# A change to a kernel

A Trainium2 kernel in Tile. Each change is traced through the code before it is run; then its result is given, and at the end why.

## The inputs

The reference program's inputs, by name, type and shape:

~~~text
L0_attn_x: float32 [32, 256, 128]
L0_attn_Wkqv: float32 [16, 128, 264]
L0_attn_bkqv: float32 [16, 264]
L0_attn_Wp: float32 [128, 128]
L0_attn_bp: float32 [128]
L0_ffn_gate_w: float32 [16, 128]
L0_ffn_e_bias: float32 [16]
L0_ffn_gate_proj: float32 [16, 64, 128]
L0_ffn_up_proj: float32 [16, 64, 128]
L0_ffn_down_proj: float32 [16, 128, 64]
L0_ffn_shared_gate_w: float32 [64, 128]
L0_ffn_shared_up_w: float32 [64, 128]
L0_ffn_shared_down_w: float32 [128, 64]
L1_attn_wq: float32 [128, 128]
L1_attn_wk: float32 [128, 128]
L1_attn_wv: float32 [128, 128]
L1_attn_wo: float32 [128, 128]
L1_ffn_w1: float32 [128, 512]
L1_ffn_b1: float32 [512]
L1_ffn_w2: float32 [512, 128]
L1_ffn_b2: float32 [128]
~~~

## The kernel

This version passes the check below. Parts that the changes do not touch are left out, as marked.

~~~python
import math
from contextlib import ExitStack
import concourse.bass as bass
import concourse.tile as tile
from concourse import mybir
from concourse._compat import with_exitstack
from concourse.masks import make_identity
F32 = mybir.dt.float32
BF16 = mybir.dt.bfloat16
AF = mybir.ActivationFunctionType
ALU = mybir.AluOpType
AX = mybir.AxisListType
PSUM = bass.MemoryType.PSUM
P = 128
B, N, D = 32, 256, 128
T = B * N
TG = 4
GT = TG * P
NG = T // GT
QUAD = 4
EPS = 1e-5
H = 16
DH = D // H
ROWS = 32
HG = P // ROWS
NHG = H // HG
# ... lines 27 to 32 left out
class Net:
    def __init__(self, ctx, tc, w, out):
        self.tc, self.nc, self.w, self.out = tc, tc.nc, w, out
        nc = self.nc
        self.const = const = ctx.enter_context(tc.tile_pool(name="const", bufs=1))
        self.ident = const.tile([P, P], F32, name="ident")
        make_identity(nc, self.ident)
        self.eps = const.tile([P, 1], F32, name="eps")
        nc.gpsimd.memset(self.eps, EPS)
        self.xg = []
        x = w["x"]
        for g in range(NG):
            t = const.tile([P, TG, D], F32, name=f"x{g}")
            eng = nc.sync if g % 2 == 0 else nc.gpsimd
            eng.dma_start(out=t, in_=x[g * GT : (g + 1) * GT, :].rearrange("(t p) d -> p t d", p=P))
            self.xg.append(t)
# ... lines 49 to 58 left out
    def stats(self, pool, quad):
        nc = self.nc
        n = QUAD * TG
        mv = pool.tile([P, n, 2], F32, tag="mv", name=f"mv{quad}")
        for i in range(n):
            st = pool.tile([P, nc.vector.BN_STATS_DIM], F32, tag="st", bufs=4, name=f"st{quad}_{i}")
            nc.vector.bn_stats(st, self.xg[quad * QUAD + i // TG][:, i % TG, :])
            nc.vector.bn_aggr(mv[:, i, :], st)
        rstd = pool.tile([P, n], F32, tag="rstd", name=f"rstd{quad}")
        nc.scalar.activation(rstd, mv[:, :, 1], AF.Sqrt, bias=self.eps)
        nc.vector.reciprocal(rstd, rstd)
        return mv, rstd
    def normed(self, pool, psum, tag, g, mv, rstd, bufs=2):
        nc = self.nc
        xn = pool.tile([P, TG, D], F32, tag="xn", bufs=2, name=f"xn{g}")
        for t in range(TG):
            i = (g % QUAD) * TG + t
            nc.vector.tensor_scalar(
                xn[:, t, :], self.xg[g][:, t, :], mv[:, i, 0:1], rstd[:, i : i + 1], ALU.subtract, ALU.mult
            )
        ps = psum.tile([P, GT], F32, tag=tag, name=f"xnT_ps{g}")
        for t in range(TG):
            nc.tensor.transpose(ps[:, t * P : (t + 1) * P], xn[:, t, :], self.ident)
        xT = pool.tile([P, GT], F32, tag="xT", bufs=bufs, name=f"xT{g}")
        nc.scalar.copy(xT, ps)
        return xT
    def add_transposed(self, pool, psum, tag, g, yT):
        nc = self.nc
        ps = psum.tile([P, TG, D], F32, tag=tag, name=f"y_ps{g}")
        for t in range(TG):
            nc.tensor.transpose(ps[:, t, :], yT[:, t * P : (t + 1) * P], self.ident)
        nc.vector.tensor_add(self.xg[g], ps, self.xg[g])
    def value_tiles(self, pool, n):
        nc = self.nc
        tiles = []
        for i in range(2):
            va = pool.tile([P, n, H, ROWS], F32, name=f"va{i}")
            nc.gpsimd.memset(va, 0.0)
            nc.gpsimd.memset(va[:, :, :, DH : DH + 1], 1.0)
            tiles.append(va)
        return tiles
    def causal_attention(self, prep):
        nc, tc = self.nc, self.tc
        scale = 1.0 / math.sqrt(D)
        with (
            tc.tile_pool(name="a0w", bufs=1) as wp,
            tc.tile_pool(name="a0", bufs=2) as pool,
            tc.tile_pool(name="a0ps", bufs=2, space=PSUM) as psum,
        ):
            w_v = wp.tile([P, D], F32, name="w_v")
            m_all = wp.tile([P, H, D], F32, name="m_all")
            m_bias = wp.tile([P, H], F32, name="m_bias")
            c_w = wp.tile([P, H], F32, name="c_w")
# ... lines 112 to 115 left out
            mask = wp.tile([P, N], F32, name="mask")
            nc.gpsimd.memset(mask, 0.0)
            nc.gpsimd.affine_select(
                out=mask, in_=mask, pattern=[[-1, N]], compare_op=ALU.is_ge,
                fill=MASKED, base=P, channel_multiplier=1,
            )
            vas = self.value_tiles(wp, TG)
            w_p = self.load(wp, "wp")
            halves = []
            for i in range(2):
                half = [
                    pool.tile([P, HG, N], F32, tag=t, bufs=3, name=f"{n}{i}").rearrange("p h (l d) -> p (h l) d", l=2)
                    for t, n in (("p1", "wq"), ("pa", "wk"))
                ]
                for h in range(0, H // 2, HG):
                    for x, n, eng in zip(half, ("wq", "wk"), (nc.scalar, nc.sync)):
                        o = i * H // 2 + h
                        eng.dma_start(out=x[:, h : h + HG], in_=self.w[n][:, o : o + HG])
                halves.append(half)
            bk, bq = self.load(wp, "bk"), self.load(wp, "bq")
            nc.scalar.dma_start(out=w_v, in_=self.w["wv"])
            vecs = psum.tile([P, 3, H], F32, tag="pj", name="vecs")
            for h in range(0, H, HG):
                wq, wk = (x[:, h % (H // 2) : h % (H // 2) + HG] for x in halves[h // (H // 2)])
                ps = psum.tile([P, HG, D], F32, tag="s", bufs=3, name=f"m_ps{h}")
                for j in range(HG):
                    nc.tensor.matmul(ps[:, j], wq[:, j], wk[:, j], start=True, stop=True)
                nc.scalar.copy(m_all[:, h : h + HG], ps)
            for h in range(H):
                wq, wk = (x[:, h % (H // 2)] for x in halves[h // (H // 2)])
                nc.tensor.matmul(vecs[:, 0, h : h + 1], wk, bq[:, h : h + 1], start=True, stop=True)
                nc.tensor.matmul(vecs[:, 1, h : h + 1], wq, bk[:, h : h + 1], start=True, stop=True)
            bb = wp.tile([P, H], F32, name="bb")
            nc.vector.tensor_mul(bb, bq, bk)
            nc.tensor.matmul(vecs[:, 2], ones, bb, start=True, stop=True)
# ... lines 151 to 187 stand in the diff
                hs = slice(hg * HG, (hg + 1) * HG)
                lo = pool.tile([P, 2, HG], F32, tag="lo", bufs=3, name=f"lo_{name}")
                p0 = pool.tile([P, HG, P], F32, tag="p0", bufs=3, name=f"p0_{name}")
                p1 = pool.tile([P, HG, N], F32, tag="p1", bufs=3, name=f"p1_{name}")
                def masked(out, x, m, accum):
                    nc.vector.tensor_tensor_reduce(
                        out=out, in0=x, in1=m, scale=-scale, scalar=3e38, op0=ALU.add, op1=ALU.min, accum_out=accum
                    )
                s0 = psum.tile([P, HG, P], F32, tag="s", bufs=3, name=f"s0_{name}")
                for j in range(HG):
# ... lines 198 to 203 stand in the diff
                        nc.tensor.matmul(
                            s[:, l], tT[:, j + l, o + P : o + N], xT[:, o : o + N], start=True, stop=True
# ... lines 206 to 233 stand in the diff
                va = G["va"]
                for _, _, i, pa, pb in pair:
                    for k in range(2):
                        for j in range(HG):
                            nc.tensor.matmul(
                                av[j * ROWS : (j + 1) * ROWS, i, k * P :], va[:, 2 * i + k, hg * HG + j, :],
# ... lines 240 to 248 stand in the diff
                        nc.tensor.transpose(
                            o_ps[:, hg * HG : (hg + 1) * HG, :].rearrange("p h r -> p (h r)"),
                            oT[:, hg, (2 * i + k) * P : (2 * i + k + 1) * P],
                            self.ident,
                        )
# ... lines 254 to 306 stand in the diff
        self.gate_w, self.e_bias = self.load(keep, "gate_w", nc.gpsimd), self.load_row(keep, "e_bias")
        self.before = {}
        for m in (NE, ng):
            self.before[m] = keep.tile([P, m, m], F32, name=f"before{m}")
            nc.gpsimd.memset(self.before[m], 1.0)
            nc.gpsimd.affine_select(
                out=self.before[m], in_=self.before[m], pattern=[[1, m], [-1, m]], compare_op=ALU.is_gt,
                fill=0.0, base=0, channel_multiplier=0,
            )
        self.xt = [dram.tile([P, GT], F32, name=f"xt{g}") for g in range(NG)]
        self.rows = [dram.tile([NE, GT], F32, name=f"rows{g}") for g in range(NG)]
# ... lines 318 to 320 left out
    def preparation(self, quad, pool, psum, tag):
        nc = self.nc
        n = QUAD * TG
        ng = NE // NPG
        groups = range(quad * QUAD, (quad + 1) * QUAD)
        def tile_of(name, shape):
            return pool.tile(shape, F32, tag=name, name=f"{name}{quad}")
        mv, rstd = tile_of("rmv", [P, n, 2]), tile_of("rrstd", [P, n])
        s, c = tile_of("score", [P, n, NE]), tile_of("choice", [P, n, NE])
        wt = tile_of("wt", [P, n, NE])
        def statistics(g):
            for t in range(TG):
                st = pool.tile([P, nc.vector.BN_STATS_DIM], F32, tag="rst", bufs=2, name=f"rst{g}_{t}")
                nc.vector.bn_stats(st, self.xg[g][:, t, :])
                nc.vector.bn_aggr(mv[:, (g % QUAD) * TG + t, :], st)
# ... lines 336 to 354 stand in the diff
                    logits[:, t, :], xT[:, t * P : (t + 1) * P], self.gate_w, start=True, stop=True
                )
            part = slice((g % QUAD) * TG, (g % QUAD + 1) * TG)
            nc.scalar.activation(s[:, part], logits, AF.Tanh, scale=0.5)
        def compare(part, x, m, out, name):
            k = part.stop - part.start
            a = x[:, part].unsqueeze(3).to_broadcast([P, k, m, m])
            b = x[:, part].unsqueeze(2).to_broadcast([P, k, m, m])
            gt = pool.tile([P, k, m, m], F32, tag=f"gt{m}", name=f"gt{name}")
            nc.vector.tensor_tensor(gt, b, a, ALU.is_gt)
# ... lines 365 to 369 left out
        def best_groups():
            nc.vector.tensor_scalar(s, s, 0.5, 0.5, ALU.mult, ALU.add)
            nc.vector.tensor_add(c, s, self.e_bias.unsqueeze(1).to_broadcast([P, n, NE]))
            c4 = c.rearrange("p n (g e) -> p (n g) e", e=NPG)
            hi, lo = tile_of("rhi", [P, n * ng, 2]), tile_of("rlo", [P, n * ng, 2])
            nc.vector.tensor_tensor(hi, c4[:, :, 0:2], c4[:, :, 2:4], ALU.max)
            nc.vector.tensor_tensor(lo, c4[:, :, 0:2], c4[:, :, 2:4], ALU.min)
# ... lines 377 to 379 left out
            nc.vector.tensor_tensor(lom, lo[:, :, 0:1], lo[:, :, 1:2], ALU.max)
# ... lines 381 to 389 left out
        def weights(g):
            part = slice((g % QUAD) * TG, (g % QUAD + 1) * TG)
            rank = pool.tile([P, n, NE], F32, tag="rank", name=f"rank{g}")
            compare(part, c, NE, rank, f"e{g}")
            w = wt[:, part]
            nc.vector.scalar_tensor_tensor(w, rank[:, part], TOP_K - 0.5, s[:, part], ALU.is_lt, ALU.mult)
            tot = pool.tile([P, TG, 1], F32, tag="tot", name=f"tot{g}")
            nc.vector.tensor_reduce(tot, w, AX.X, ALU.add)
            nc.vector.tensor_scalar(tot, tot, 1e-20, None, ALU.add)
            nc.vector.reciprocal(tot, tot)
            nc.vector.scalar_tensor_tensor(w, w, SCALING, tot.to_broadcast([P, TG, NE]), ALU.mult, ALU.mult)
        def turned(g):
            ps = psum.tile([NE, GT], F32, tag=tag, name=f"wT_ps{g}")
            for t in range(TG):
                nc.tensor.transpose(ps[:, t * P : (t + 1) * P], wt[:, (g % QUAD) * TG + t, :], self.ident)
            wT = pool.tile([NE, GT], F32, tag="wT", name=f"wT{g}")
            nc.scalar.copy(wT, ps)
            nc.sync.dma_start(out=self.rows[g], in_=wT)
# ... lines 408 to 415 stand in the diff
        self.xc = [dram.tile([P, GT], F32, name=f"xc{g}") for g in range(NG)]
        self.rv = keep.tile([P, NG, TG], F32, name="rv")
        self.ra = keep.tile([P, NG, TG, 2, H], F32, name="ra")
        self.ends = keep.tile([P, 2, NG], F32, name="ends")
        self.flag = keep.tile([1, 1], mybir.dt.int32, name="flag")
    def survey(self, pool, psum, g):
        nc = self.nc
        mv = pool.tile([P, TG, 2], F32, tag="smv", name=f"smv{g}")
        xn = pool.tile([P, TG, D], F32, tag="sxn", bufs=1, name=f"sxn{g}")
        for t in range(TG):
            st = pool.tile([P, nc.vector.BN_STATS_DIM], F32, tag="sst", bufs=4, name=f"sst{g}_{t}")
            nc.vector.bn_stats(st, self.xg[g][:, t, :])
            nc.vector.bn_aggr(mv[:, t, :], st)
            nc.gpsimd.tensor_scalar(xn[:, t, :], self.xg[g][:, t, :], mv[:, t, 0:1], None, ALU.subtract)
        rv = self.rv[:, g]
        nc.vector.tensor_scalar(rv, mv[:, :, 1], EPS, None, ALU.add)
        nc.vector.reciprocal(rv, rv)
        ps = psum.tile([P, GT], F32, tag="w", name=f"xc_ps{g}")
        for t in range(TG):
            nc.tensor.transpose(ps[:, t * P : (t + 1) * P], xn[:, t, :], self.ident)
        xc = pool.tile([P, GT], F32, tag="sxc", name=f"sxc{g}")
        nc.scalar.copy(xc, ps)
        nc.sync.dma_start(out=self.xc[g], in_=xc)
        n2 = pool.tile([P, TG, 2 * H], F32, tag="sn2", name=f"sn2_{g}")
        for i in range(2):
            qk = psum.tile([P, 2, 2 * D], F32, tag="w", name=f"sqk{g}_{i}")
# ... lines 442 to 446 left out
            sq = pool.tile([P, 2, 2 * D], F32, tag="ssq", bufs=1, name=f"ssq{g}_{i}")
            nc.scalar.activation(sq, qk, AF.Square)
            nc.vector.tensor_reduce(
                n2[:, 2 * i : 2 * i + 2], sq.rearrange("p t (h d) -> p t h d", d=DH), AX.X, ALU.add
# ... lines 451 to 455 left out
        nc.vector.tensor_scalar(ra, n2, -1.0, 1.0, ALU.mult, ALU.add)
        nc.vector.reciprocal(ra, ra)
    def survey_result(self, pool, psum):
# ... lines 459 to 466 left out
        ps = psum.tile([1, P], F32, tag="w", name="flag_ps")
        nc.tensor.transpose(ps, least, self.ident)
        nc.vector.tensor_reduce(self.flag, ps, AX.X, ALU.min)
    def experts(self, prep):
        nc, tc = self.nc, self.tc
        NCH = NE * INTER // P
        w_g, w_u, w_d, s_g, s_u, s_d = (self.w_e[n] for n in ("w_g", "w_u", "w_d", "s_g", "s_u", "s_d"))
        with (
            tc.tile_pool(name="mo", bufs=2) as pool,
            tc.tile_pool(name="mops", bufs=2, space=PSUM) as psum,
        ):
            def fetched(g):
                xT = pool.tile([P, GT], F32, tag="xT", bufs=3, name=f"bxT{g}")
                nc.sync.dma_start(out=xT, in_=self.xt[g])
                wb = pool.tile([P, NCH, GT], F32, tag="wb", bufs=3, name=f"wb{g}")
                rows = self.rows[g].rearrange("(c e) t -> e c t", e=2)
                for c in range(0, NCH, 1 if g == 0 else NCH):
                    cs = slice(c, c + 1 if g == 0 else NCH)
                    for e in range(2):
                        nc.sync.dma_start(
                            out=wb[e * INTER : (e + 1) * INTER, cs], in_=rows[e, cs].partition_broadcast(INTER)
                        )
                return xT, wb
            pieces = self.preparation(NG // QUAD - 1, prep, psum, "w")
            ready = fetched(0)
            for g in range(NG):
                xT, wb = ready
                y_ps = psum.tile([P, GT], F32, tag="y", name=f"y_ps{g}")
                for c in range(NCH + 1):
                    if c == 1 and g + 1 < NG:
# ... lines 497 to 502 left out
                    g_ps = psum.tile([P, GT], F32, tag="g", name=f"g_ps{g}_{c}")
                    nc.tensor.matmul(g_ps[:m, :], wg, xT, start=True, stop=True)
                    u_ps = psum.tile([P, GT], F32, tag="u", name=f"u_ps{g}_{c}")
                    nc.tensor.matmul(u_ps[:m, :], wu, xT, start=True, stop=True)
                    act = pool.tile([P, GT], F32, tag="act", bufs=3, name=f"act{g}_{c}")
# ... lines 508 to 512 left out
                    if c % 2 == 1 and pieces:
                        pieces.pop(0)()
                yT = pool.tile([P, GT], F32, tag="yT", name=f"yT{g}")
                nc.scalar.copy(yT, y_ps)
# ... lines 517 to 519 left out
    def queue_after(self, ins, last):
        if last is not None:
            self.tc.add_manual_dep(
                ins.ins, last.ins.name,
# ... lines 524 to 527 left out
    def hyperbolic_attention(self):
# ... lines 529 to 533 left out
        with (
            tc.tile_pool(name="a1w", bufs=1) as wp,
            tc.tile_pool(name="a1", bufs=2) as pool,
            tc.tile_pool(name="a1ps", bufs=2, space=PSUM) as psum,
        ):
            w_qkv, w_o = self.load(wp, "w_qkv"), self.load(wp, "w_o")
            nc.vector.tensor_scalar(w_qkv[:, D : 2 * D], w_qkv[:, D : 2 * D], -4.0, None, ALU.mult)
            vas = []
            for i in range(3):
                va = wp.tile([P, 2, H, ROWS], F32, name=f"va{i}")
                nc.gpsimd.memset(va, 0.0)
                nc.gpsimd.memset(va[:, :, :, DH : DH + 1], 1.0)
                vas.append(va)
# ... lines 547 to 555 left out
            nc.vector.reduce_sum(
                row_of[:, 0:HG], self.ident.rearrange("p (h r) -> p h r", h=HG)[:, :, PART:USED], axis=AX.X
            )
            nc.vector.reduce_sum(only_b, row_of[:, 0:HG], axis=AX.X)
            nc.vector.tensor_scalar(only_a, only_b, -1.0, 1.0, ALU.mult, ALU.add)
            def front(b, xT):
                o = (b % 2) * N
                qk = psum.tile([P, 2, 2, D], F32, tag="m", name=f"qk{b}")
                v_ps = psum.tile([P, 2, D], F32, tag="m", name=f"v1_ps{b}")
                for t in range(2):
                    xt = xT[:, o + t * P : o + (t + 1) * P]
                    nc.tensor.matmul(qk[:, t, :, :], xt, w_qkv[:, 0 : 2 * D], start=True, stop=True)
                    nc.tensor.matmul(v_ps[:, t, :], xt, w_qkv[:, 2 * D :], start=True, stop=True)
                va = vas[b % 3]
                heads = qk.rearrange("p t s (h d) -> p t s h d", h=H)
                nc.vector.tensor_scalar(
                    qa[:, :, :, 0:DH], heads[:, :, 0], LIMIT, -LIMIT, ALU.min, ALU.max
                )
                nc.vector.tensor_scalar(
                    ka[:, :, :, 0:DH], heads[:, :, 1], 4 * LIMIT, -4 * LIMIT, ALU.min, ALU.max
                )
                nc.scalar.copy(va[:, :, :, 0:DH], v_ps.rearrange("p t (h d) -> p t h d", h=H))
                sq = pool.tile([P, 2, 2, H, DH], F32, tag="sq", bufs=1, name=f"sq{b}")
                for s, x in enumerate((qa, ka)):
                    nc.gpsimd.tensor_mul(sq[:, s], x[:, :, :, 0:DH], x[:, :, :, 0:DH])
                n2 = pool.tile([P, 2, 2, H], F32, tag="n2", bufs=1, name=f"n2_{b}")
                nc.vector.tensor_reduce(n2, sq, AX.X, ALU.add)
                nc.gpsimd.tensor_scalar(n2[:, 1], n2[:, 1], 1.0 / 16, None, ALU.mult)
                a = pool.tile([P, 2, 2, H], F32, tag="a", bufs=1, name=f"a{b}")
                pairs = [x.rearrange("p s t (g k i) -> p (s t g) k i", k=2, i=2) for x in (a, n2)]
                for k in range(2):
                    nc.gpsimd.tensor_scalar(
                        pairs[0][:, :, k], pairs[1][:, :, 1 - k], -1.0, 1.0, ALU.mult, ALU.add
                    )
                r = pool.tile([P, 2, 2, H], F32, tag="r", bufs=1, name=f"r{b}")
                nc.gpsimd.tensor_scalar(r, a, 0.0, 1e-19, ALU.is_equal, ALU.mult)
                nc.gpsimd.tensor_add(r, r, a)
                nc.vector.reciprocal(r, r)
# ... lines 594 to 598 left out
                nc.gpsimd.tensor_scalar(qa[:, :, :, 11:12], col(r, 0), -1.0, 0.0, ALU.mult, ALU.max)
                nc.gpsimd.tensor_scalar(qa[:, :, :, 12:13], col(a, 0), 0.0, FAR, ALU.is_ge, ALU.mult)
# ... lines 601 to 606 left out
            def turn(b):
                qA = pool.tile([P, NHG, N], F32, tag="qA", name=f"qA{b}")
                qB = pool.tile([P, NHG, N], F32, tag="qB", name=f"qB{b}")
                kT = pool.tile([P, NHG, N], F32, tag="kT", name=f"kT1_{b}")
                for x in (ka, qa):
                    for hg in range(0, NHG, 2):
                        ps = psum.tile([P, 2, N], F32, tag="m", name=f"T1_ps{b}_{hg}")
                        for j in range(2):
                            for t in range(2):
                                nc.tensor.transpose(
                                    ps[:, j, t * P : (t + 1) * P],
                                    x[:, t, (hg + j) * HG : (hg + j + 1) * HG, :].rearrange("p h r -> p (h r)"),
                                    self.ident,
                                )
                        if x is ka:
                            nc.vector.tensor_copy(kT[:, hg : hg + 2], ps)
                        else:
                            nc.scalar.mul(qA[:, hg : hg + 2], ps, only_a)
                            if hg:
                                nc.vector.tensor_scalar(qB[:, hg : hg + 2], ps, only_b, None, ALU.mult)
                            else:
                                nc.scalar.mul(qB[:, hg : hg + 2], ps, only_b)
                return qA, qB, kT
            def pair(b, hg, j, rows_of, tt):
# ... lines 631 to 652 left out
            def mix(b, hg, c, va, oT):
                av = psum.tile([P, N], F32, tag="m", name=f"av1_{b}_{hg}")
                for kc in range(2):
                    for j in range(HG):
                        nc.tensor.matmul(
                            av[j * ROWS : (j + 1) * ROWS, :], va[:, kc, hg * HG + j, :], c[:, j, kc, :],
                            start=kc == 0, stop=kc == 1,
                        )
                if hg % 2:
                    nc.vector.tensor_copy(oT[:, hg, :], av)
                else:
                    nc.scalar.copy(oT[:, hg, :], av)
            def merge(b, oT):
                g, t0 = b // 2, b % 2 * 2
                sa = pool.tile([P, 2, H, DH], F32, tag="sa", name=f"sa1_{b}")
# ... lines 668 to 678 left out
                sT_ps = psum.tile([P, N], F32, tag="m", name=f"sT1_ps{b}")
# ... lines 680 to 683 left out
                sT = pool.tile([P, N], F32, tag="sT", name=f"sT1_{b}")
                nc.scalar.copy(sT, sT_ps)
                pr = psum.tile([P, 2, D], F32, tag="m", name=f"pr1_{b}")
# ... lines 687 to 691 left out
            def statistics(quad):
                nonlocal acts
                n = QUAD * TG
                mv = pool.tile([P, n, 2], F32, tag="mv", name=f"mv{quad}")
                for i in range(n):
                    st = pool.tile([P, nc.vector.BN_STATS_DIM], F32, tag="st", bufs=4, name=f"st{quad}_{i}")
                    nc.vector.bn_stats(st, self.xg[quad * QUAD + i // TG][:, i % TG, :])
                    nc.vector.bn_aggr(mv[:, i, :], st)
                rstd = pool.tile([P, n], F32, tag="rstd", name=f"rstd{quad}")
                acts = self.queue_after(nc.scalar.activation(rstd, mv[:, :, 1], AF.Sqrt, bias=self.eps), acts)
                nc.vector.reciprocal(rstd, rstd)
                return mv, rstd
# ... lines 704 to 709 left out
            stat = statistics(0)
            va_of = {0: begin(0)}
            rows_of = turn(0)
            last = None
            for b in range(B + 1):
                tts, vs = [], []
                if b + 1 < B and (b + 1) % (2 * QUAD) == 0:
                    stat = statistics((b + 1) // (2 * QUAD))
                if last:
# ... lines 719 to 727 left out
                    oT = pool.tile([P, NHG, N], F32, tag="oT", bufs=1, name=f"oT1_{b - 1}")
# ... lines 729 to 748 left out
                if b < B:
                    last = (tts, vs)
                    rows_of = next_rows if b + 1 < B else None
    def far_attention(self):
        nc, tc = self.nc, self.tc
        w_qkv, w_o = self.w_qkv, self.w_o
        with (
            tc.tile_pool(name="a2w", bufs=1) as wp,
            tc.tile_pool(name="a2", bufs=2) as pool,
            tc.tile_pool(name="a2ps", bufs=2, space=PSUM) as psum,
        ):
            vas = []
            for i in range(3):
                va = wp.tile([P, 2, H, ROWS], F32, name=f"fva{i}")
# ... lines 763 to 769 left out
            rstd = wp.tile([P, NG, TG], F32, name="frstd")
# ... lines 771 to 805 left out
            def values(b):
                g, ts = chunks(b)
                v_ps = psum.tile([P, 2, D], F32, tag="m", name=f"fv_ps{b}")
                for t in range(2):
                    i = ts.start + t
                    nc.tensor.matmul(
                        v_ps[:, t], xcs[g][:, i * P : (i + 1) * P], w_qkv[:, 2 * D :], start=True, stop=True
                    )
                def scaled_values():
                    for t in range(2):
                        nc.scalar.mul(
                            vas[b % 3][:, t, :, 0:DH], v_ps[:, t].rearrange("p (h d) -> p h d", h=H),
                            rstd[:, g, ts.start + t : ts.start + t + 1],
                        )
                return scaled_values
            def turned(b, x, hg):
                ps = psum.tile([P, 2, N], F32, tag="m", name=f"fT_ps{b}_{hg}")
                for j in range(2):
                    for t in range(2):
                        nc.tensor.transpose(
                            ps[:, j, t * P : (t + 1) * P],
                            x[:, t, (hg + j) * HG : (hg + j + 1) * HG, :].rearrange("p h r -> p (h r)"),
                            self.ident,
                        )
                return ps
            def row_tiles(b):
                return [pool.tile([P, NHG, N], F32, tag=t, name=f"f{t}{b}") for t in ("qT", "kT")]
            def scores(b, hg, rows_of):
                qT, kT = rows_of
                tiles = [psum.tile([P, 2, 2, N], F32, tag="sc", bufs=3, name=f"fs{b}_{hg}_{i}") for i in range(2)]
                for kc in range(2):
                    for j in range(HG):
                        rows = slice(j * ROWS, (j + 1) * ROWS)
                        nc.tensor.matmul(
                            tiles[j // 2][:, j % 2, kc], kT[rows, hg, kc * P : (kc + 1) * P], qT[rows, hg],
                            start=True, stop=True,
                        )
                return tiles
# ... lines 844 to 847 left out
            def mixed(b, hg, c):
                av = psum.tile([P, N], F32, tag="m", name=f"fav{b}_{hg}")
                va = vas[b % 3]
# ... lines 851 to 857 left out
            def outputs(b, k, sa):
# ... lines 859 to 865 left out
                def divided():
                    rs = pool.tile([P, H, 1], F32, tag="rs", name=f"frs{b}_{k}")
                    nc.vector.reciprocal(rs, o_ps[:, :, DH : DH + 1])
                    nc.vector.tensor_mul(sa[:, k], o_ps[:, :, 0:DH], rs.to_broadcast([P, H, DH]))
# ... lines 870 to 877 left out
            def projected(b, sT):
                g, ts = chunks(b)
                pr = psum.tile([P, 2, D], F32, tag="m", name=f"fpr{b}")
                for k in range(2):
                    nc.tensor.matmul(pr[:, k, :], sT[:, k * P : (k + 1) * P], w_o, start=True, stop=True)
                x = self.xg[g][:, ts, :]
                return lambda: nc.vector.tensor_add(x, pr, x)
# ... lines 885 to 903 left out
            def run():
# ... lines 905 to 914 left out
                for b in range(B + 2):
# ... lines 916 to 920 left out
                        oTs[pv[2]] = pool.tile([P, NHG, N], F32, tag="oT", name=f"foT{pv[2]}")
                    if pp:
                        sa = pool.tile([P, 2, H, DH], F32, tag="sa", name=f"fsa{pp[2]}")
                        sT = pool.tile([P, N], F32, tag="sT", name=f"fsT{pp[2]}")
                    if b % 2 == 0 and b + 2 < B:
                        centred(b // 2 + 1)
                    def first(s):
                        if now:
                            tts.append(pool.tile([P, HG, 2, N], F32, tag="tt", bufs=6, name=f"ft{b}_{s}"))
                            vs.append(pool.tile([P, HG, 2, N], F32, tag="v", bufs=7, name=f"fv{b}_{s}"))
                            clamped(tiles[0], tts[s], vs[s], 0)
                    def second(s):
                        nonlocal tiles
                        if now:
                            old = tiles
                            if s + 1 < NHG:
                                tiles = scores(b, s + 1, rows_of)
                            elif ahead is not None:
                                tiles = scores(ahead, 0, next_rows)
                            clamped(old[1], tts[s], vs[s], 1)
# ... lines 941 to 1006 left out
    def feed_forward(self):
        nc, tc = self.nc, self.tc
        NCH = WIDTH // P
        with (
            tc.tile_pool(name="ffw", bufs=1) as wp,
            tc.tile_pool(name="ff", bufs=2) as pool,
            tc.tile_pool(name="ffps", bufs=2, space=PSUM) as psum,
        ):
            w1, b1, w2, b2 = (self.load(wp, n) for n in ("w1", "b1", "w2", "b2"))
            for g in range(NG):
                if g % QUAD == 0:
                    mv, rstd = self.stats(pool, g // QUAD)
                xT = self.normed(pool, psum, "m", g, mv, rstd)
# ... lines 1020 to 1035 left out
def tile_net(ctx: ExitStack, tc: tile.TileContext, w: dict[str, bass.AP], out: bass.AP):
    net = Net(ctx, tc, w, out)
    with (
        tc.tile_pool(name="keep", bufs=1) as keep,
        tc.tile_pool(name="keepdr", bufs=1, space=bass.MemoryType.DRAM) as dram,
    ):
        with tc.tile_pool(name="ew", bufs=1) as ew, tc.tile_pool(name="prep", bufs=1) as prep:
# ... lines 1043 to 1097 left out
~~~

## The check

Each version is built for the chip and then run in the instruction-level simulator with its race detector on. The run must end, and the outputs must be finite and agree with the reference within bounds. A version can fail by a data race, a semaphore race, a deadlock, NaN or inf, wrong values, a read of memory that it has not written, or a refusal by the build. The simulator fills memory that was never written with NaN and refuses most reads of bytes that still belong to an earlier tile. Tile gives a tile its slot at its first write; tiles of one tag take their slots in the order in which the code first writes them, while other ready work may be reordered; a deadlock over slots is found when the kernel is built.

## Change 1, to the kernel above

~~~diff
--- before.py
+++ after.py
@@ -151,37 +151,67 @@
             nc.vector.tensor_copy(m_bias, vecs[:, 0])
             nc.vector.tensor_copy(c_w, vecs[:, 1])
             nc.vector.tensor_copy(c_0, vecs[:, 2])
-            def group(g):
-                xT = self.normed(pool, psum, "pj", g, *stat)
+            stat = {}
+            def statistics(g):
+                q = g // QUAD
+                if q not in stat:
+                    stat[q] = [
+                        pool.tile([P, QUAD * TG] + x, F32, tag=n, name=f"{n}{q}") for n, x in (("mv", [2]), ("rstd", []))
+                    ]
+                for t in range(TG):
+                    st = pool.tile([P, nc.vector.BN_STATS_DIM], F32, tag="st", bufs=4, name=f"st{g}_{t}")
+                    nc.vector.bn_stats(st, self.xg[g][:, t, :])
+                    nc.vector.bn_aggr(stat[q][0][:, (g % QUAD) * TG + t, :], st)
+            def deviations(q):
+                mv, rstd = stat[q]
+                nc.scalar.activation(rstd, mv[:, :, 1], AF.Sqrt, bias=self.eps)
+                nc.vector.reciprocal(rstd, rstd)
+            def normed(g):
+                mv, rstd = stat[g // QUAD]
+                xn = pool.tile([P, TG, D], F32, tag="xn", bufs=2, name=f"xn{g}")
+                for t in range(TG):
+                    i = (g % QUAD) * TG + t
+                    nc.vector.tensor_scalar(
+                        xn[:, t, :], self.xg[g][:, t, :], mv[:, i, 0:1], rstd[:, i : i + 1], ALU.subtract, ALU.mult
+                    )
                 nc.gpsimd.tensor_add(
                     self.xg[g], self.xg[g], bp.unsqueeze(1).to_broadcast([P, TG, D])
                 )
+                oT = pool.tile([P, NHG, GT], F32, tag="oT", name=f"oT{g}")
+                groups[g] = {"g": g, "xn": xn, "va": vas[g % 2], "oT": oT}
+            def tokens(g):
+                ps = psum.tile([P, GT], F32, tag="pj", name=f"xnT_ps{g}")
+                for t in range(TG):
+                    nc.tensor.transpose(ps[:, t * P : (t + 1) * P], groups[g]["xn"][:, t, :], self.ident)
+                xT = groups[g]["xT"] = pool.tile([P, GT], F32, tag="xT", name=f"xT{g}")
+                nc.scalar.copy(xT, ps)
+            def values(g):
+                G = groups[g]
                 v_ps = psum.tile([P, TG, D], F32, tag="pj", name=f"v_ps{g}")
-                c_ps = psum.tile([P, TG, H], F32, tag="pj", name=f"c_ps{g}")
                 for t in range(TG):
-                    xt = xT[:, t * P : (t + 1) * P]
-                    nc.tensor.matmul(v_ps[:, t, :], xt, w_v, start=True, stop=True)
-                    nc.tensor.matmul(c_ps[:, t, :], xt, c_w, start=True, stop=True)
-                va = vas[g % 2]
+                    nc.tensor.matmul(v_ps[:, t, :], G["xT"][:, t * P : (t + 1) * P], w_v, start=True, stop=True)
                 nc.vector.tensor_add(
-                    va[:, :, :, 0:DH],
+                    G["va"][:, :, :, 0:DH],
                     v_ps.rearrange("p t (h d) -> p t h d", h=H),
                     bv.rearrange("p (h d) -> p h d", h=H).unsqueeze(1).to_broadcast([P, TG, H, DH]),
                 )
-                cs = pool.tile([P, TG, H], F32, tag="cs", name=f"cs{g}")
+            def constants(g):
+                G = groups[g]
+                c_ps = psum.tile([P, TG, H], F32, tag="pj", name=f"c_ps{g}")
+                for t in range(TG):
+                    nc.tensor.matmul(c_ps[:, t, :], G["xT"][:, t * P : (t + 1) * P], c_w, start=True, stop=True)
+                cs = G["cs"] = pool.tile([P, TG, H], F32, tag="cs", name=f"cs{g}")
                 nc.vector.tensor_add(cs, c_ps, c_0.unsqueeze(1).to_broadcast([P, TG, H]))
                 nc.vector.tensor_scalar(cs, cs, scale, None, ALU.mult)
-                oT = pool.tile([P, NHG, GT], F32, tag="oT", name=f"oT{g}")
-                return {"g": g, "xT": xT, "va": va, "cs": cs, "oT": oT}
-            def queries(G, hg):
-                tT = pool.tile([P, HG, GT], F32, tag="tT", bufs=3, name=f"tT{G['g']}_{hg}")
-                for j in range(HG):
+            def queries(G, hg, js):
+                if js[0] == 0:
+                    tTs[G["g"], hg] = pool.tile([P, HG, GT], F32, tag="tT", bufs=3, name=f"tT{G['g']}_{hg}")
+                for j in js:
                     h = hg * HG + j
                     ps = psum.tile([P, GT], F32, tag="pj", name=f"t_ps{G['g']}_{h}")
                     nc.tensor.matmul(ps, m_all[:, h], G["xT"], start=True, stop=True)
-                    nc.scalar.activation(tT[:, j], ps, AF.Identity, bias=m_bias[:, h : h + 1])
-                return tT
-            def scores(G, hg, i, tT):
+                    nc.scalar.activation(tTs[G["g"], hg][:, j], ps, AF.Identity, bias=m_bias[:, h : h + 1])
+            def scores(G, hg, i, tT, between):
                 name = f"{G['g']}_{hg}_{i}"
                 o = i * N
                 xT = G["xT"]
@@ -198,6 +228,7 @@
                     nc.tensor.matmul(s0[:, j], tT[:, j, o : o + P], xT[:, o : o + P], start=True, stop=True)
                 for j in range(HG):
                     masked(p0[:, j], s0[:, j], mask[:, P:], lo[:, 0, j : j + 1])
+                between[0]()
                 for j in range(0, HG, 2):
                     s = psum.tile([P, 2, N], F32, tag="s", bufs=3, name=f"s1_{name}_{j}")
                     for l in range(2):
@@ -206,28 +237,32 @@
                         )
                     for l in range(2):
                         masked(p1[:, j + l], s[:, l], mask, lo[:, 1, j + l : j + l + 1])
+                    between[1 + j // 2]()
                 cs = G["cs"][:, 2 * i : 2 * i + 2, hs]
                 nc.vector.tensor_sub(lo, lo, cs)
                 nc.vector.tensor_add(lo, lo, cs)
-                for j in range(HG):
-                    nc.scalar.activation(p0[:, j], p0[:, j], AF.Exp, bias=lo[:, 0, j : j + 1], scale=-1.0)
-                for j in range(HG):
-                    nc.scalar.activation(p1[:, j], p1[:, j], AF.Exp, bias=lo[:, 1, j : j + 1], scale=-1.0)
+                for j in range(0, HG, 2):
+                    for p, c in ((p0, 0), (p1, 1)):
+                        for l in (j, j + 1):
+                            nc.scalar.activation(
+                                p[:, l], p[:, l], AF.Exp, bias=lo[:, c, l : l + 1], scale=-1.0
+                            )
                 return p0, p1
             def turn(name, p0, p1):
                 pa = pool.tile([P, HG, N], F32, tag="pa", bufs=3, name=f"pa_{name}")
                 pb = pool.tile([P, HG, P], F32, tag="pb", bufs=3, name=f"pb_{name}")
-                for j in range(0, HG, 2):
+                def first(j, copy):
                     ps = psum.tile([P, 2, N], F32, tag="pT", name=f"pa_ps_{name}_{j}")
                     for l in range(2):
                         nc.tensor.transpose(ps[:, l, 0:P], p0[:, j + l], self.ident)
                         nc.tensor.transpose(ps[:, l, P:], p1[:, j + l, 0:P], self.ident)
-                    (nc.scalar.copy if j else nc.vector.tensor_copy)(pa[:, j : j + 2], ps)
-                ps = psum.tile([P, HG, P], F32, tag="pT", name=f"pb_ps_{name}")
-                for j in range(HG):
-                    nc.tensor.transpose(ps[:, j], p1[:, j, P:], self.ident)
-                nc.vector.tensor_copy(pb, ps)
-                return pa, pb
+                    copy(pa[:, j : j + 2], ps)
+                def second():
+                    ps = psum.tile([P, HG, P], F32, tag="pT", name=f"pb_ps_{name}")
+                    for j in range(HG):
+                        nc.tensor.transpose(ps[:, j], p1[:, j, P:], self.ident)
+                    nc.vector.tensor_copy(pb, ps)
+                return (pa, pb), (lambda: first(0, nc.vector.tensor_copy), lambda: first(2, nc.scalar.copy), second)
             def mix(pair):
                 G, hg = pair[0][:2]
                 av = psum.tile([P, 2, N], F32, tag="av", bufs=1, name=f"av{G['g']}_{hg}")
@@ -240,9 +275,9 @@
                                 pb[:, j] if k else pa[:, j], start=k == 0, stop=k == 1,
                             )
                 nc.scalar.copy(G["oT"][:, hg], av.rearrange("p i n -> p (i n)"))
-            def merge(G, i):
+            def divided(G, i):
                 g, oT = G["g"], G["oT"]
-                sa = pool.tile([P, 2, H, DH], F32, tag="sa", name=f"sa{g}_{i}")
+                sa = G["sa", i] = pool.tile([P, 2, H, DH], F32, tag="sa", name=f"sa{g}_{i}")
                 for k in range(2):
                     o_ps = psum.tile([P, H, ROWS], F32, tag="pj", name=f"o_ps{g}_{i}_{k}")
                     for hg in range(NHG):
@@ -254,53 +289,85 @@
                     rs = pool.tile([P, H, 1], F32, tag="rs", name=f"rs{g}_{i}_{k}")
                     nc.vector.reciprocal(rs, o_ps[:, :, DH : DH + 1])
                     nc.vector.tensor_mul(sa[:, k], o_ps[:, :, 0:DH], rs.to_broadcast([P, H, DH]))
-                sT_ps = psum.tile([P, N], F32, tag="pj", name=f"sT_ps{g}_{i}")
-                for k in range(2):
-                    nc.tensor.transpose(
-                        sT_ps[:, k * P : (k + 1) * P], sa[:, k].rearrange("p h d -> p (h d)"), self.ident
-                    )
-                sT = pool.tile([P, N], F32, tag="sT", name=f"sT{g}_{i}")
+            def turned_back(G):
+                sT_ps = psum.tile([P, GT], F32, tag="pj", name=f"sT_ps{G['g']}")
+                for i in range(2):
+                    for k in range(2):
+                        nc.tensor.transpose(
+                            sT_ps[:, (2 * i + k) * P : (2 * i + k + 1) * P],
+                            G["sa", i][:, k].rearrange("p h d -> p (h d)"), self.ident,
+                        )
+                sT = G["sT"] = pool.tile([P, GT], F32, tag="sT", bufs=1, name=f"sT{G['g']}")
                 nc.scalar.copy(sT, sT_ps)
-                pr = psum.tile([P, 2, D], F32, tag="pj", name=f"pr{g}_{i}")
-                for k in range(2):
-                    nc.tensor.matmul(pr[:, k, :], sT[:, k * P : (k + 1) * P], w_p, start=True, stop=True)
-                x = self.xg[g][:, 2 * i : 2 * i + 2, :]
+            def projected(G):
+                pr = psum.tile([P, TG, D], F32, tag="pj", name=f"pr{G['g']}")
+                for t in range(TG):
+                    nc.tensor.matmul(pr[:, t, :], G["sT"][:, t * P : (t + 1) * P], w_p, start=True, stop=True)
+                x = self.xg[G["g"]]
                 nc.vector.tensor_add(x, pr, x)
-            stat = self.stats(pool, 0)
             units = [(g, hg, i) for g in range(NG) for hg in range(NHG) for i in range(2)]
-            groups, tTs = {0: group(0)}, {}
-            tTs[0, 0] = queries(groups[0], 0)
-            turned, scored, pieces = [], None, []
-            for n in range(len(units) + 2):
+            per = NHG * 2
+            last = len(units)
+            groups, tTs, pieces, pair = {}, {}, [], []
+            at = [[] for _ in range(last + 2)]
+            for g in range(1, NG):
+                for f, n in ((normed, 7), (tokens, 6), (values, 4), (constants, 2)):
+                    at[g * per - n].append(lambda f=f, g=g: f(g))
+            for g in range(QUAD, NG):
+                at[g // QUAD * QUAD * per - 12 + g % QUAD].append(lambda g=g: statistics(g))
+            for q in range(1, NG // QUAD):
+                at[q * QUAD * per - 8].append(lambda q=q: deviations(q))
+            for g in range(NG - 1):
+                n = (g + 1) * per
+                at[n + 2].append(lambda g=g: divided(groups[g], 0))
+                at[n + 4].append(lambda g=g: divided(groups[g], 1))
+                at[n + 6].append(lambda g=g: turned_back(groups[g]))
+                at[n + 8].append(lambda g=g: projected(groups[g]))
+                if (g + 1) % QUAD == 0:
+                    at[n + 8].append(lambda g=g: pieces.extend(self.preparation(g // QUAD, prep, psum, "pj")))
+            def step(n, scored):
+                later = units[n + 2] if n + 2 < last else None
+                if later:
+                    queries(groups[later[0]], later[1], (2 * later[2], 2 * later[2] + 1))
+                half, between = None, (lambda: None,) * 3
+                if scored:
+                    G, hg, i, p0, p1 = scored
+                    half, between = turn(f"{G['g']}_{hg}_{i}", p0, p1)
+                new = None
+                if n < last:
+                    g, hg, i = units[n]
+                    new = (groups[g], hg, i, *scores(groups[g], hg, i, tTs[g, hg], between))
+                else:
+                    for f in between:
+                        f()
+                if len(pair) == 2:
+                    mix(pair)
+                    pair.clear()
+                if half:
+                    pair.append((G, hg, i, *half))
+                for f in at[n]:
+                    f()
                 if pieces:
                     pieces.pop(0)()
-                later = units[n + 4] if n + 4 < len(units) else None
-                if later and later[1:] == (0, 0):
-                    if later[0] % QUAD == 0:
-                        stat = self.stats(pool, later[0] // QUAD)
-                    groups[later[0]] = group(later[0])
-                new, half = None, None
-                if n < len(units):
-                    g, hg, i = units[n]
-                    new = (groups[g], hg, i, *scores(groups[g], hg, i, tTs[g, hg]))
-                if scored:
-                    G, hg, i, p0, p1 = scored
-                    half = (G, hg, i, *turn(f"{G['g']}_{hg}_{i}", p0, p1))
-                later = units[n + 2] if n + 2 < len(units) else None
-                if later and later[2] == 0:
-                    tTs[later[:2]] = queries(groups[later[0]], later[1])
-                if len(turned) == 2:
-                    mix(turned)
-                    if turned[0][1] == NHG - 1:
-                        for i in range(2):
-                            merge(turned[0][0], i)
-                        g = turned[0][0]["g"]
-                        if (g + 1) % QUAD == 0 and g + 1 < NG:
-                            pieces += self.preparation(g // QUAD, prep, psum, "pj")
-                    turned = []
-                if half:
-                    turned.append(half)
-                scored = new
+                return new
+            for g in range(QUAD):
+                statistics(g)
+            deviations(0)
+            normed(0)
+            tokens(0)
+            for js in ((0, 1), (2, 3)):
+                queries(groups[0], 0, js)
+            values(0)
+            constants(0)
+            scored = None
+            if True:
+                for n in range(last + 2):
+                    scored = step(n, scored)
+            G = groups[NG - 1]
+            for i in range(2):
+                divided(G, i)
+            turned_back(G)
+            projected(G)
     def routing_tiles(self, keep, dram):
         nc = self.nc
         ng = NE // NPG
@@ -336,19 +403,23 @@
         def deviations():
             nc.scalar.activation(rstd, mv[:, :, 1], AF.Sqrt, bias=self.eps)
             nc.vector.reciprocal(rstd, rstd)
-        def scored(g):
-            xn = pool.tile([P, TG, D], F32, tag="rxn", name=f"rxn{g}")
+        parts = {}
+        def normed(g):
+            xn = parts["xn"] = pool.tile([P, TG, D], F32, tag="rxn", name=f"rxn{g}")
             for t in range(TG):
                 i = (g % QUAD) * TG + t
                 nc.gpsimd.tensor_scalar(
                     xn[:, t, :], self.xg[g][:, t, :], mv[:, i, 0:1], rstd[:, i : i + 1], ALU.subtract, ALU.mult
                 )
+        def tokens(g):
             ps = psum.tile([P, GT], F32, tag=tag, name=f"rxT_ps{g}")
             for t in range(TG):
-                nc.tensor.transpose(ps[:, t * P : (t + 1) * P], xn[:, t, :], self.ident)
-            xT = pool.tile([P, GT], F32, tag="rxT", name=f"rxT{g}")
+                nc.tensor.transpose(ps[:, t * P : (t + 1) * P], parts["xn"][:, t, :], self.ident)
+            xT = parts["xT"] = pool.tile([P, GT], F32, tag="rxT", name=f"rxT{g}")
             nc.scalar.copy(xT, ps)
             nc.sync.dma_start(out=self.xt[g], in_=xT)
+        def scored(g):
+            xT = parts["xT"]
             logits = psum.tile([P, TG, NE], F32, tag=tag, name=f"logits{g}")
             for t in range(TG):
                 nc.tensor.matmul(
@@ -408,8 +479,9 @@
         def each(f):
             return [lambda g=g: f(g) for g in groups]
         return [
-            *each(statistics), deviations, *each(scored), best_groups,
-            *(f for g in groups for f in ((lambda g=g: weights(g)), (lambda g=g: turned(g)))),
+            *each(statistics), deviations,
+            *(lambda f=f, g=g: f(g) for g in groups for f in (normed, tokens, scored)), best_groups,
+            *(lambda f=f, g=g: f(g) for g in groups for f in (weights, turned)),
         ]
     def survey_tiles(self, keep, dram):
         self.w_qkv, self.w_o = self.load(keep, "w_qkv", self.nc.sync), self.load(keep, "w_o", self.nc.sync)
~~~

### Trace

1. Hunks in order.
 - Hunk 1: `group(g)` is split into `normed`, `tokens`, `values`, `constants`, and `statistics` and `deviations` stand in for `self.stats`. It touches tags mv, rstd, st, xn, oT, xT, cs and PSUM tag pj. `queries` takes a `js` list and fills tT in two halves. `scores` takes `between`.
 - Hunks 2 and 3: `between` calls are put among the score matmuls, the Exp order is changed, and `turn` returns tiles plus three closures (tags pa, pb, pT).
 - Hunk 4: `merge` becomes `divided`, which keeps sa in `G["sa", i]`.
 - Hunk 5: `turned_back` (sT is [P, GT], bufs=1) and `projected`; the `at` schedule; `step`, which keeps `pair` and runs `mix`; then a tail for the last group.
 - Hunk 6: `scored` in `preparation` becomes `normed`, `tokens`, `scored`, sharing `parts`.
 - Hunk 7: the piece list grows to match.

2. Sizes: T = 8192, NG = 16, NHG = 4, per = 8, last = 128, and `at` has 130 lists. The largest index is for g = 14: n = 120 and n + 8 = 128, so it fits. The smallest is for g = 1: 8 - 7 = 1. Statistics for quad 1 begin at 32 - 12 = 20. No index is negative.

3. Is every statistic written before it is read? Quad 0 is done before the loop. For q = 1, `statistics` run at steps 20 to 23, `deviations` at 24, and `normed(4)` at 25. The sums come from xg[4..7] before `normed` adds bp there. For q = 3 the steps are 84 to 87, 88 and 89. Tag mv has two slots; quad 2 first writes at step 52, and quad 0's last read is `normed(3)` at step 17, so no slot is held too long.

4. Are xT, va, cs and tT ready? For g = 1: `normed` at 1, `tokens` at 2, `values` at 4, `constants` at 6, and scores of unit 8 at step 8. `queries` for unit 8 runs at step 6 with heads 0 and 1, and at step 7 (unit 9) with heads 2 and 3. All four heads stand before step 8. For g = 0, both `js` pairs run before the loop, and step 0 takes units[2] = (0, 1, 0). `js[0] == 0` creates the tile once per hg. The slot of xT[2], written at step 10, was xT[0]'s, last read by scores at step 7. vas[0] is rewritten by `values(2)` at step 12, after group 0's last mix at step 9.

5. PSUM: pj 2, s 3, pT 2, av 1, eight banks in all. Each pj tile is written and read out in one function, so no later pj tile waits on a holder further on in the code. The s tiles likewise are read by `masked` before or beside the `between` calls, and pT tiles are copied out at once.

6. pa and pb have three slots. In step 3 `between` turns unit 2 while units 0 and 1 wait in `pair`: three tiles live. `mix(pair)` then releases two, and unit 3 is turned in step 4. This suffices.

7. Which labels enter `pair`? In `step`: `G, hg, i, p0, p1 = scored` names the previous unit. `half, between = turn(...)` uses these correctly. Then, when n < last, `g, hg, i = units[n]` rebinds `hg` and `i` to the current unit. Only afterwards comes `pair.append((G, hg, i, *half))`. G stays the old one, while hg and i are the new unit's. Does any line restore them? None between the two does.

8. By hand, first trips. Step 1: scored is unit 0 = (0, 0, 0), units[1] = (0, 0, 1), and the entry becomes (G0, 0, 1, pa0, pb0). Step 2: scored is unit 1, units[2] = (0, 1, 0), and the entry becomes (G0, 1, 0, pa1, pb1). Step 3: `G, hg = pair[0][:2]` gives hg = 0, which is right. In `for _, _, i, pa, pb in pair`, unit 0's probabilities meet `va[:, 2 * i + k, ...]` with i = 1, and unit 1's meet i = 0. Sequence 0's weights are multiplied with sequence 1's values, and the result goes into sequence 1's half of av. This is finite, fully written and wrong.

9. A middle trip, around a group's end: step 7 appends unit 6 as (G0, 3, 1); step 8 has scored unit 7 and units[8] = (1, 0, 0), so it appends (G0, 0, 0). `mix` at step 9 takes hg = 3 from the first entry, and i = 1 then 0. Both halves of av are written again, still swapped.

10. The last trip. Step 127: scored is unit 126 = (15, 3, 0), units[127] = (15, 3, 1), and the entry is (G15, 3, 1, ...). Step 128: n < last is false, so no rebinding occurs; scored is unit 127 and the entry is (G15, 3, 1, ...). Step 129: `mix(pair)` runs with i = 1 for both entries. Every matmul writes `av[j * ROWS : (j + 1) * ROWS, 1, k * P :]`; av[:, 0, :] of this tile is never written. Then `nc.scalar.copy(G["oT"][:, hg], av.rearrange("p i n -> p (i n)"))` reads all 512 columns.

11. What lies in av[:, 0]? av has bufs=1 and fills one 2 KiB bank, so those 256 columns hold the data of the av tile for (15, 2). Per the Trainium skill's PSUM page, a `first_mm` matmul clears written-bits over the bank and leaves unwritten bytes' old data in place, so nothing writes them here. Under the stated check, which refuses most reads of bytes still belonging to an earlier tile, this read is refused. This happens during the run, before outputs are compared.

12. Remaining places. `divided(groups[g], 0)` at 8(g+1)+2 follows the last mix at 8(g+1)+1. `turned_back` at +6 reads both sa tiles, written at +2 and +4. `projected` at +8 precedes the `preparation` entry appended to the same list. The pieces number 4 + 1 + 12 + 1 + 8 = 26; the third quad's run over steps 104 to 129, exactly 26. `parts["xn"]` is written by `normed` one piece before `tokens` reads it, and `parts["xT"]` one piece before `scored`.

13. Weighing. One fault, the rebinding of `hg` and `i`, has two effects. The swapped sequences give wrong numbers that would show only at the comparison. The final `mix` leaves half of av unwritten and the copy reads it, which stops the simulator earlier and is certain on every schedule. The forecast is a refused read of another tile's bytes, with wrong values as the second possibility.

Verdict before the run: it reads memory that it has not written, or goes out of bounds (chance of passing: 2 in 100).

### Result

The version read memory that it had not written, or went out of bounds.

~~~text
RuntimeError: Attempt to read data for psum tensor av15_3_10970 (id: 1266) accessed memory that's potentially conflicting with
  - av15_2_10904 (line 268, id: 1260)
~~~

## Trying a fix

Step 7 found the rebinding; steps 10 and 11 foretold this read. The tensor read, av15_3_10970 (id 1266), is the tile of the last `mix`; av15_2_10904 (id 1260, line 268) is the earlier owner of the bytes in its unwritten half. Separate names for the new unit suffice.

~~~diff
--- before.py
+++ after.py
@@ -336,6 +336,6 @@
                 new = None
                 if n < last:
-                    g, hg, i = units[n]
-                    new = (groups[g], hg, i, *scores(groups[g], hg, i, tTs[g, hg], between))
+                    g, new_hg, new_i = units[n]
+                    new = (groups[g], new_hg, new_i, *scores(groups[g], new_hg, new_i, tTs[g, new_hg], between))
                 else:
                     for f in between:
~~~

`pair.append` now keeps the labels unpacked from `scored`, so each pair holds i = 0 and 1 under one hg. Every `mix` fills both halves of av, and each sequence's weights meet its own values. No tile, slot or step moves, so the build should hold as before. The remaining risk is a fault after the last `mix`, in the tail or the split `preparation`, that the stopped run had not reached or compared. Chance of passing: 90 in 100.

The patched version passed the check.

The patched version passed, so the run ended, the outputs agreed with the reference, and nothing behind the stopped `mix` failed the check; it was not run on a chip. The patch cures the fault: entries in `pair` keep the finished unit's labels. It adds no order and gives up no overlap and no part of the change. The printed lines show no other place to mend.

## Why change 1 failed

The deciding rule is the check's stated refusal to read bytes that still belong to an earlier tile. Before the change, the loop read `units[n]` first, unpacked `scored` after it, and built `half = (G, hg, i, *turn(...))` at once, so no later line could relabel the entry.

A chip would compute wrong values too. By the code, the pairs before the last swap the two sequences of a group, and the last copies stale columns.

The trace in hindsight. The forecast before the run was right. Step 7 found the rebinding, and step 10 decided the outcome by running units 126 and 127 to two entries with i = 1; both hold. Recounted: 130 lists in `at`, the largest index 128, three pa tiles live at step 3, eight PSUM banks, 26 pieces over steps 104 to 129.

The result settles step 11: the earlier owner is the av tile of (15, 2), as stated. The swapped sequences of steps 8 and 9 follow from the code, but the failing run stopped before the comparison; the patched version has neither effect. Neither deciding step rested on left-out lines or a guess.

To carry over. When one body unpacks two pipeline stages into the same names, check whether the later unpacking rebinds names that a line after it still needs for the other stage. Run the last trip too, where the rebinding branch is skipped and the labels stop matching the earlier pattern.
